# A change to a kernel

A Trainium2 kernel in raw Bass. Each change is traced through the code before it is run; then its result is given, and at the end why.

## The inputs

From the reference program:

~~~python
kernel_name = 'mk_adaln_d2_jaxref_r8_e32f8c'
~~~

The reference program's inputs, by name, type and shape:

~~~text
L0_attn_x: float32 [16, 256, 128]
L0_attn_Wq: float32 [128, 128]
L0_attn_bq: float32 [128]
L0_attn_gq: float32 [128]
L0_attn_betaq: float32 [128]
L0_attn_Wk: float32 [128, 128]
L0_attn_bk: float32 [128]
L0_attn_gk: float32 [128]
L0_attn_betak: float32 [128]
L0_attn_Wv: float32 [128, 128]
L0_attn_bv: float32 [128]
L0_attn_gv: float32 [128]
L0_attn_betav: float32 [128]
L0_attn_Wfq: float32 [128, 128]
L0_attn_bfq: float32 [128]
L0_attn_Wfk: float32 [128, 128]
L0_attn_bfk: float32 [128]
L0_attn_ga: float32 [128]
L0_attn_ba: float32 [128]
L0_attn_W1: float32 [128, 512]
L0_attn_b1: float32 [512]
L0_attn_W2: float32 [512, 128]
L0_attn_b2: float32 [128]
L0_ffn_Wqkv: float32 [6, 128, 3072]
L0_ffn_q_scale: float32 [6, 64]
L0_ffn_k_scale: float32 [6, 64]
L0_ffn_Wo: float32 [6, 1024, 128]
L0_ffn_ln_g: float32 [6, 128]
L0_ffn_ln_b: float32 [6, 128]
L0_ffn_W1: float32 [6, 128, 682]
L0_ffn_b1: float32 [6, 682]
L0_ffn_W2: float32 [6, 341, 128]
L0_ffn_b2: float32 [6, 128]
L0_c: float32 [16, 128]
L0_wmod: float32 [128, 768]
L1_attn_Wq: float32 [128, 1024]
L1_attn_Wkv: float32 [128, 128]
L1_attn_Wout: float32 [1024, 128]
L1_attn_bout: float32 [128]
L1_attn_rel_emb: float32 [32, 16]
L1_ffn_w1: float32 [128, 512]
L1_ffn_b1: float32 [512]
L1_ffn_w2: float32 [512, 128]
L1_ffn_b2: float32 [128]
L1_c: float32 [16, 128]
L1_wmod: float32 [128, 768]
~~~

## The kernel

This version passes the check below. Parts that the changes do not touch are left out, as marked.

~~~python
import concourse.bass as bass
from concourse import mybir
from contextlib import ExitStack
F32 = mybir.dt.float32
BF16 = mybir.dt.bfloat16
F32R = mybir.dt.float32r
ALU = mybir.AluOpType
ACT = mybir.ActivationFunctionType
AX = mybir.AxisListType
D = 128
NB = 16
SEQ = 256
TOK = NB * SEQ
GRP = 512
NGRP = TOK // GRP
# ... lines 16 to 25 left out
GCH = 3
# ... lines 27 to 36 left out
def three_passes(nc, out, lhs, rhs, start=True, stop=True):
    nc.tensor.matmul(out, lhs[0], rhs[0], start=start, stop=False)
    nc.tensor.matmul(out, lhs[0], rhs[1], start=False, stop=False)
    return nc.tensor.matmul(out, lhs[1], rhs[0], start=False, stop=stop)
# ... lines 41 to 50 left out
class Group:
    def __init__(self, at, loop=None, step=1, base=0, first=0):
        self.at, self.loop, self.step, self.base, self.first = at, loop, step, base, first
        self.par = at % 2
# ... lines 55 to 62 left out
    def cols(self, start=0, size=GRP):
        if self.loop is None:
            begin = (self.first + self.at) * GRP + start
            return slice(begin, begin + size)
        return bass.ds(self.loop * (GRP * self.step) + (self.at * GRP + start), size)
# ... lines 68 to 71 left out
def skewed(eng, order, steps, n=NGRP):
# ... lines 73 to 90 left out
LN_RING = 4
def spelled(order, steps, n=NGRP, first=0):
    turns = lambda name: NGRP if name == "split" else n
# ... lines 94 to 105 left out
def layernorm_modulate(nc, tag, g, dst, scale, bias, from_dram=None, residual=None, load=None, split=None,
                       n_groups=NGRP, first=0, ahead=0):
    with ExitStack() as ctx:
        sb = lambda n, s, d=F32: ctx.enter_context(nc.sbuf_tensor(tag + n, s, d))
        ps = lambda n: ctx.enter_context(nc.psum_tensor(tag + n, [128, GRP], F32))
# ... lines 111 to 117 left out
        TA = [ps(f"ta{n}") for n in range(LN_RING)]
# ... lines 119 to 123 left out
        with nc.Block() as block:
# ... lines 125 to 136 left out
            elif load:
                @block.sync
                def _(sp):
                    for n in range(NGRP):
                        load(sp, n)
            @block.tensor
            def _(pe):
                def front(u):
# ... lines 145 to 149 left out
                    for t in range(TPG):
                        last = nc.tensor.transpose(TA[u.at % LN_RING][:, t * D:(t + 1) * D], src[:, u.at % LN_RING, t, :], g.ident[:, :])
# ... lines 152 to 161 left out
            def _(dve):
                def rows(u):
                    return src[:, u.at % LN_RING] if from_dram is not None else TA[u.at % LN_RING][:, :].rearrange(
# ... lines 165 to 185 left out
                def add_residual(u):
                    for q in range(SPG):
                        here = u.cols(q * SEQ, SEQ)
                        last = nc.vector.scalar_tensor_tensor(out=g.xT[:, here], in0=g.yT[:, here], scalar=residual[:, u.seq(q)],
# ... lines 190 to 210 left out
            def _(act):
                def front(u):
                    if from_dram is None:
# ... lines 214 to 216 left out
                        nc.scalar.activation(src[:, u.at % LN_RING].rearrange("p t f -> p (t f)"), g.xT[:, u.cols()],
                                             ACT.Copy).then_inc(src_ready[u.at % LN_RING], 1)
                    else:
                        act.wait_ge(turned, u.count(1, 1))
                        nc.scalar.activation(g.xT[:, u.cols()], TA[u.at % LN_RING][:, :], ACT.Copy).then_inc(x_done, 1)
                def back(u):
                    act.wait_ge(back_done, u.count(1, 1))
                    for q in range(SPG):
                        nc.scalar.activation(dst[:, u.cols(q * SEQ, SEQ)], TB[u.par][:, q * SEQ:(q + 1) * SEQ],
# ... lines 226 to 229 left out
def layer_weights(nc, ctx):
    sb = lambda n, s, d=F32: ctx.enter_context(nc.sbuf_tensor("lw_" + n, s, d))
    parts = ("high", "low")
    return type("LayerWeights", (), dict(
# ... lines 234 to 238 left out
        w2=sb("w2", [128, GCH, D]), w2p=[sb("w2_" + n, [128, GCH, D], F32R) for n in parts], b1=sb("b1", [128, 2, GCH]),
        vec=sb("vec", [128, 3]),
        **{n: nc.alloc_semaphore("lw_" + n) for n in ("w_loaded", "w_o", "w_first", "w_low")}))
def shifted_sequence_load(sp, g, lw, first, loaded):
    sp.dma_start(lw.xs[0:64, :], g.yT[0:64, bass.ds(first, SEQ)]).then_inc(loaded, 16)
    sp.dma_start(lw.xs[64:128, 1:SEQ], g.yT[64:128, bass.ds(first, SEQ - 1)]).then_inc(loaded, 16)
def shifted_group_load(sp, g, lw, u, loaded):
    sp.dma_start(lw.fs[0:64, :], g.yT[0:64, u.cols()]).then_inc(loaded, 16)
    for q in range(SPG):
        sp.dma_start(lw.fs[64:128, q * SEQ + 1:(q + 1) * SEQ], g.yT[64:128, u.cols(q * SEQ, SEQ - 1)]).then_inc(loaded, 16)
# ... lines 249 to 266 left out
def vector_load(sp, layer, lw, n, v, loaded):
    sp.dma_start(lw.vec[:, n:n + 1], v[bass.ds(layer, 1), :].rearrange("l p -> p l")).then_inc(loaded, 16)
# ... lines 269 to 276 left out
WPARTS = NGRP - 2
WCOLS = 3 * INNER // WPARTS
class Slot:
    def __init__(self, layer, k, lead, loop=None, ahead=0):
        self.layer, self.k, self.lead, self.loop, self.tail = layer, k, lead, loop, lead == NB
# ... lines 282 to 306 left out
class LayerGroup(Group):
    def __init__(self, layer, at, loop=None, step=1):
        super().__init__(at, loop, step)
        self.layer, self.final = layer, isinstance(layer, int)
    def before(self):
        return LayerGroup(self.layer, self.at - 1, self.loop, self.step)
    def n(self, per, r, lag=0):
        return self.layer * (per * NGRP) + self.count(per, r, lag)
# ... lines 315 to 325 left out
def groups(eng, layer, multiply, closing, turn=None, norm=None, split=None):
    def step(f, *at):
        return (lambda: f(LayerGroup(layer, *at))) if f else (lambda: None)
    nothing = lambda: None
    with eng.Fori(0, (NGRP - 4) // 2) as loop:
        for n in (1, 2):
            multiply(LayerGroup(layer, n, loop, 2), step(turn, n + 2, loop, 2), step(norm, n + 1, loop, 2), step(split, n + 1, loop, 2))
    multiply(LayerGroup(layer, NGRP - 3), step(turn, NGRP - 1), step(norm, NGRP - 2), step(split, NGRP - 2))
    multiply(LayerGroup(layer, NGRP - 2), nothing, step(norm, NGRP - 1), step(split, NGRP - 1))
    if isinstance(layer, int):
        multiply(LayerGroup(layer, NGRP - 1), nothing, nothing, nothing)
    else:
        closing(LayerGroup(layer, NGRP - 1), Slot(layer, 0, 0, ahead=1), Slot(layer, 1, 0, ahead=1))
# ... lines 339 to 344 left out
LL_SEMS = (
# ... lines 346 to 352 left out
    "xn_out", "gate_done", "a_done", "gelu_done", "act_done", "down_done", "y_out")
# ... lines 354 to 365 left out
def local_layers(nc, g, w, lw):
    yT, ident, pick, maskb = g.yT, g.ident, g.pickb, g.maskb
    Y0 = PR * VW
    with ExitStack() as ctx:
        sb = lambda n, s, d=F32: ctx.enter_context(nc.sbuf_tensor("wa_" + n, s, d))
        gb = lambda n, s, d=F32: ctx.enter_context(nc.sbuf_tensor("gm_" + n, s, d))
        ps = lambda n, *s: ctx.enter_context(nc.psum_tensor("wa_" + n, [128, *s, 512], F32))
# ... lines 373 to 376 left out
        w1, w2, w2p, b1, vec = lw.w1, lw.w2, lw.w2p, lw.b1, lw.vec
# ... lines 378 to 380 left out
        xp = [sb(f"x{n}", [128, SEQ], F32R) for n in ("high", "low")]
        sq = sb("sq", [128, 2 * HG, HD])
        t1 = sb("t1", [128, 2, 2, HG, HD])
        t2 = sb("t2", [128, 2, 2, HG, HD])
        raw = sb("raw", [128, 2 * HG, 2])
        ss = sb("ss", [128, 2, 2 * HG])
        lg = sb("lg", [128, 2 * HG])
        rg = sb("rg", [128, 2, 2 * HG])
        rc = sb("rc", [128, 2 * HG])
        rn = sb("rn", [128, 2, 2 * HG])
        qT = sb("qT", [128, 2, PR, 128])
        kT = sb("kT", [128, 2, PR, WIN + SEQ])
        vt = sb("vt", [128, UPS, 2, PR, VW])
        vv = sb("vv", [128, UPS, WPT, PR, VW])
        pb = sb("pb", [128, 2, PR, 2, KEYS])
        pT = sb("pT", [128, 2, PR, 128])
        nm = sb("nm", [128, 2, 2, PR])
        rs = sb("rs", [128, 2, PR])
        on = sb("on", [128, 2, PR, 2, HD])
        oT = sb("oT", [128, 2, HEADS // 2, 128])
        st = gb("st", [128, TPG, 6])
        mv = gb("mv", [128, TPG, 2])
        rstd = gb("rstd", [128, TPG])
        varp = gb("varp", [128, TPG])
        tick = gb("tick", [128, 1])
        xn = gb("xn", [128, TPG, D])
        xnT = gb("xnT", [128, GRP])
        gp = [gb(f"x{n}", [128, 2, GRP], F32R) for n in ("high", "low")]
        gl = gb("gl", [128, 2, GRP])
        hid = gb("hid", [128, 2, GRP])
        high, low = ([gb(f"hid_{n}{j}", [128, GRP], F32R) for j in range(places)] for n, places in (("high", GCH), ("low", 2)))
# ... lines 412 to 418 stand in the diff
            @block.sync
            def _(sp):
                sp.wait_ge(s.pads, 1)
                shifted_sequence_load(sp, g, lw, 0, s.xs_ready)
                def slot(u):
                    sp.wait_ge(s.v_out, u.count(1, 0, 1))
                    for e in range(2):
                        tile = vt[:, u.k, e]
                        half = slice(64 * e, 64 * e + 64)
                        for n in range(1, WPT):
                            sp.dma_start(vv[half, u.k, n], tile[(n - 1) * WIN:(n + 1) * WIN]).then_inc(
                                v_ready[u.k], 16)
                        sp.dma_start(vv[64 * e + WIN:64 * e + 64, u.k, 0], tile[0:WIN]).then_inc(v_ready[u.k], 16)
                        if u.tile(0) == 1:
                            sp.dma_start(vv[64 * e:64 * e + WIN, u.k, 0], vt[128 - WIN:128, u.k - 2, e]).then_inc(
                                v_ready[u.k], 16)
                    if u.k == 1 and u.lead < NB - 1:
                        sp.wait_ge(s.split_done, u.sequence(4, u.lead, 4))
                        first = (u.lead + 1) * SEQ
                        shifted_sequence_load(sp, g, lw, first if u.loop is None else u.loop * SEQ + first, s.xs_ready)
                    if u.lead == 0 and u.k == 2:
                        sp.wait_ge(s.y_out, u.layer * NGRP + 1)
                        gate_value_load(sp, u.layer, lw, w, s.w1_loaded)
                    if u.lead == 1 and u.k == 0:
                        down_load(sp, u.layer, lw, w, s.w2_loaded)
                    if u.lead == 1 and u.k == 1:
                        gate_bias_load(sp, u.layer, lw, w, 0, 0, s.gated_loaded)
                        gate_bias_load(sp, u.layer, lw, w, 0, 1, s.gated_loaded)
                    if u.lead == 1 and u.k == 2:
# ... lines 448 to 458 left out
                    if u.k == 0 and u.lead == NB - 1:
                        sp.wait_ge(s.wo_out, u.layer * UPL + (SPG * UPS + 2))
                        shifted_group_load(sp, g, lw, LayerGroup(u.layer, 0), s.fs_ready)
                def whole(layer, final=False):
                    units(sp, layer, slot, NB - 3)
                    for n in (1, 2):
                        u = LayerGroup(layer, n)
                        sp.wait_ge(s.fs_turned, u.n(1, 1, 1))
                        shifted_group_load(sp, g, lw, u, s.fs_ready)
                    if not final:
                        attention_weights_load(sp, layer + 1, lw, w, s.w_loaded)
                    sp.wait_ge(s.wo_out, layer * UPL + (UPL + 2))
                    if not final:
                        output_weight_load(sp, layer + 1, wo, w, s.w_o)
                    with sp.Fori(0, NGRP - 3) as loop:
                        u = LayerGroup(layer, 3, loop)
                        sp.wait_ge(s.fs_turned, u.n(1, 1, 1))
                        shifted_group_load(sp, g, lw, u, s.fs_ready)
                    if not final:
                        sp.wait_ge(s.y_out, layer * NGRP + 2)
# ... lines 479 to 485 left out
                whole(DEPTH - 1, final=True)
            @block.tensor
            def _(pe):
# ... lines 489 to 494 left out
                def project(u, out, j):
                    T, hg = u.tile(0), u.half(0)
                    three_passes(nc, out[:, :], [x[:, T * 128:(T + 1) * 128] for x in xp],
                                 [x[:, j, hg * 512:(hg + 1) * 512] for x in wqkv]).then_inc(s.proj_done, 1)
                def keys_queries(u):
# ... lines 500 to 507 left out
                    project(u, PJ[1], 1)
                    if u.was(1):
                        pe.wait_ge(s.v_out, u.count(1, 1, 1))
                    project(u, PJ[0], 0)
                def values(u):
                    pe.wait_ge(s.rot_done, u.count(2, 0, 1))
                    project(u, PJ[0], 2)
                def front(u):
# ... lines 516 to 518 left out
                    if u.has(2):
# ... lines 520 to 532 left out
                        else:
                            pe.wait_ge(s.y_out, u.layer * NGRP + 1)
                        transposes(TA, rows(0)).then_inc(s.qk_done, 1)
                    if u.has(5):
# ... lines 537 to 542 left out
                        for j in range(PR):
                            last = nc.tensor.matmul(OB[:, 0, Y0:Y0 + 128], wo[:, PR * h + j, :], oT[:, u.tile(5), PR * h + j, :],
# ... lines 545 to 553 left out
                    if u.has(4):
# ... lines 555 to 559 left out
                        transposes(TA, lambda p: on[:, u.par(4), p].rearrange("q e d -> q (e d)")).then_inc(s.oT_done, 1)
                    if u.has(0):
                        values(u)
                def back(u):
# ... lines 564 to 590 left out
                    if u.has(3):
# ... lines 592 to 594 left out
                        for p in range(PR):
                            for n in range(WPT):
                                for e in range(2):
                                    r, q = tiles64(n, e)
                                    last = nc.tensor.matmul(OB[q, e, p * VW:(p + 1) * VW], pT[r, u.par(3), p, q],
# ... lines 600 to 602 left out
                def slot(u):
                    front(u)
                    back(u)
                def turn(u):
                    pe.wait_ge(s.fs_ready, u.n(48, 48))
                    if u.has(1):
                        pe.wait_ge(s.normed, u.n(1, 1, 1))
                    else:
                        pe.wait_ge(s.rot_done, u.layer * (2 * UPL) + 2 * UPL)
                    for t in range(TPG):
                        last = nc.tensor.transpose(NA[:, t * D:(t + 1) * D], fs[:, t * D:(t + 1) * D], ident[:, :])
                    last.then_inc(s.fs_turned, 1)
                def norm(u):
                    pe.wait_ge(s.normed, u.n(1, 1))
                    if u.has(1):
                        pe.wait_ge(s.xn_out, u.n(2, 1, 1))
                    else:
                        pe.wait_ge(s.v_out, u.layer * UPL + UPL)
                    for t in range(TPG):
                        last = nc.tensor.transpose(NX[:, t * D:(t + 1) * D], xn[:, t, :], ident[:, :])
                    last.then_inc(s.xn_turned, 1)
                def chunk(u, j):
                    r = glu_rows(j)
                    wait_chunk(pe, s.gelu_done, u, GCH, max(j - 1, 0))
                    three_passes(nc, GT[j % 2][0:r, :], [x[:, GLU + j * GW:GLU + j * GW + r] for x in w1],
                                 [x[:, u.par, :] for x in gp]).then_inc(s.gate_done, 1)
                    wait_chunk(pe, s.act_done, u, GCH, max(j - 1, 0))
                    three_passes(nc, AT[j % 2][0:r, :], [x[:, j * GW:j * GW + r] for x in w1],
                                 [x[:, u.par, :] for x in gp]).then_inc(s.a_done, 1)
                def down(u, j):
# ... lines 633 to 640 stand in the diff
                    chunk(u, 0)
# ... lines 642 to 649 stand in the diff
                    pe.wait_ge(s.xn_parts, u.n(1, 1))
                    chunk(u, 0)
                    down(u.before(), 1)
                    keys_queries(one)
                    chunk(u, 1)
                    down(u.before(), 2)
                    values(one)
                    chunk(u, 2)
                    keys_queries(two)
                    down(u, 0)
                    down(u, 1)
                    down(u, 2)
                    values(two)
                def whole(layer, final=False):
                    slot(Slot(layer, 2, 0))
                    pe.wait_ge(s.w_o, layer * 16 + 16)
                    front(Slot(layer, 3, 0))
                    with pe.Fori(0, NB - 1) as loop:
                        back(Slot(layer, 3, 0, loop))
                        for k in range(UPS - 1):
                            slot(Slot(layer, k, 1, loop))
                        front(Slot(layer, 3, 1, loop))
                    back(Slot(layer, 3, NB - 1))
                    first = LayerGroup(layer, 0)
                    turn(first)
                    slot(Slot(layer, 0, NB))
                    slot(Slot(layer, 1, NB))
                    norm(first)
                    turn(LayerGroup(layer, 1))
# ... lines 679 to 684 left out
                    norm(LayerGroup(layer, 1))
                    slot(Slot(layer, 4, NB))
                    turn(LayerGroup(layer, 2))
# ... lines 688 to 691 left out
                    if final:
                        down(LayerGroup(layer, NGRP - 1), 1)
                        down(LayerGroup(layer, NGRP - 1), 2)
# ... lines 695 to 698 left out
                whole(DEPTH - 1, final=True)
            @block.scalar
            def _(act):
# ... lines 702 to 704 left out
                def squares(u, j):
# ... lines 706 to 708 left out
                    nc.scalar.activation(sq[:, j * HG:(j + 1) * HG, :], PJ[j][:, :].rearrange(
                        "p (h d) -> p h d", h=HG), ACT.Square).then_inc(s.sq_done, 1)
                def values(u):
# ... lines 712 to 716 left out
                    nc.scalar.activation(vt[:, u.k, :, :, 0:HD], PJ[0][:, :].rearrange(
                        "p (a e d) -> p e a d", a=PR, e=2), ACT.Copy).then_inc(s.v_out, 1)
                def slot(u):
# ... lines 720 to 726 left out
                    if u.has(2):
# ... lines 728 to 734 left out
                        nc.scalar.activation(qT[:, u.par(2), :, :], TA[:, :].rearrange(
# ... lines 736 to 753 left out
                    if u.has(4):
# ... lines 755 to 757 left out
                        nc.scalar.activation(oT[:, u.tile(4), PR * u.half(4):PR * (u.half(4) + 1), :],
                                             TA[:, :].rearrange("p (a b) -> p a b", a=PR),
# ... lines 760 to 765 left out
                            act.wait_ge(s.pT_done, u.count(1, 4, 1))
                        weights(0)
                        weights(1)
                def norm(u):
                    act.wait_ge(s.xn_turned, u.n(1, 1))
                    act.wait_ge(s.xn_parts, u.n(1, 1, 1))
                    nc.scalar.activation(xnT[:, :], NX[:, :], ACT.Identity, bias=vec[:, 1:2],
                                         scale=vec[:, 0:1]).then_inc(s.xn_out, 1)
                def split(u):
                    act.wait_ge(s.xn_out, u.n(2, 1))
                    if u.has(2):
                        act.wait_ge(s.a_done, u.n(GCH, GCH, 2))
                    nc.scalar.activation(gp[0][:, u.par, :], xnT[:, :], ACT.Copy).then_inc(s.xn_out, 1)
                def gelu(u, j):
                    r = glu_rows(j)
                    act.wait_ge(s.gate_done, u.n(GCH, j + 1))
                    wait_chunk(act, s.act_done, u, GCH, max(j - 1, 0))
                    nc.scalar.activation(gl[0:r, j % 2, :], GT[j % 2][0:r, :], ACT.Gelu,
                                         bias=b1[0:r, 1, j:j + 1]).then_inc(s.gelu_done, 1)
                def hidden_high(u, j):
                    r = glu_rows(j)
                    act.wait_ge(s.act_done, u.n(GCH, j + 1))
                    if u.has(1):
                        act.wait_ge(s.down_done, u.n(GCH, j + 1, 1))
                    nc.scalar.activation(high[j][0:r, :], hid[0:r, (u.par + j) % 2, :], ACT.Copy).then_inc(s.high_done, 1)
                def weights_high(u):
                    act.wait_ge(s.proj_done, u.layer * (3 * UPL) + 3 * UPL)
                    act.wait_ge(s.w_loaded, u.layer * 48 + 96)
                    here = weight_columns(u)
                    full, hi = (x[:, :, :].rearrange("p t n -> p (t n)") for x in (lw.wqkv_full, wqkv[0]))
# ... lines 796 to 801 stand in the diff
                    gelu(u, 1)
                    norm_next()
# ... lines 804 to 814 stand in the diff
                    values(one)
                    gelu(u, 2)
                    hidden_high(u, 2)
                    nc.scalar.preload_act_table_set("natural_log_exp_and_others")
                    slot(two)
                def whole(layer, final=False):
                    units(act, layer, slot, NB - 2)
                    first = LayerGroup(layer, 0)
                    slot(Slot(layer, 0, NB))
                    slot(Slot(layer, 1, NB))
                    split(first)
                    slot(Slot(layer, 2, NB))
                    nc.scalar.preload_act_table_set("gelu_and_others")
                    gelu(first, 0)
                    slot(Slot(layer, 3, NB))
                    gelu(first, 1)
                    norm(LayerGroup(layer, 1))
                    split(LayerGroup(layer, 1))
# ... lines 833 to 840 stand in the diff
                    whole(layer)
                whole(DEPTH - 1, final=True)
            @block.vector
            def _(dve):
                nc.vector.memset(xs[:, 0:1], 0.0).then_inc(s.pads, 1)
                nc.vector.memset(fs[:, :], 0.0)
                nc.vector.memset(kT[:, :, :, 0:WIN], 0.0)
                nc.vector.memset(oT[:, 1, PR:2 * PR, :], 0.0).then_inc(s.wo_out, 2)
                nc.vector.memset(vt[:, :, :, :, HD:VW], 1.0)
                nc.vector.memset(raw[:, :, 1], 1e-24)
                nc.vector.memset(vv[0:WIN, 0:2, 0, :, :], 0.0)
                nc.vector.memset(tick[:, :], 0.0).then_inc(s.y_out, 1)
                nc.vector.memset(vv[64:64 + WIN, 0:2, 0, :, :], 0.0).then_inc(s.pads, 1)
                dve.wait_ge(s.w_loaded, 48)
                def make_tables(made):
                    for t in range(2):
                        nc.vector.tensor_tensor(ctab[:, t, :, :], g.cbase[:, t, :, :], scb[:, :, :], ALU.mult)
                        nc.vector.tensor_tensor(stab[:, t, :, 32:64], g.sbase[:, t, :, 0:32], scb[:, :, 32:64], ALU.mult)
                        last = nc.vector.tensor_tensor(stab[:, t, :, 0:32], g.sbase[:, t, :, 32:64],
                                                       scb[:, :, 0:32], ALU.mult)
                    last.then_inc(s.tables, 1)
                    dve.wait_ge(s.tables, made)
                make_tables(1)
                def rotate(u, j):
                    b, T = u.par(0), u.tile(0)
                    x = PJ[j][:, :].rearrange("p (h d) -> p h d", h=HG)
                    table = lambda t: t[:, T, j, :].unsqueeze(1).broadcast_to((128, HG, HD))
                    dve.wait_ge(s.sq_done, u.count(2, 0, 1 + j))
                    if u.was(2):
                        dve.wait_ge(s.qk_done, u.count(2, 2, 2 - j))
# ... lines 871 to 893 left out
                def slot(u, between=None):
                    if u.has(0):
                        rotate(u, 0)
                    if u.has(5):
# ... lines 898 to 900 left out
                        nc.vector.tensor_tensor(yT[:, col], OB[:, 0, Y0:Y0 + 128], yT[:, col], ALU.add).then_inc(s.wo_out, 1)
# ... lines 902 to 913 left out
                    ov = OB[:, :, 0:PR * VW].rearrange("p e (a d) -> p e a d", a=PR)
# ... lines 915 to 928 left out
                rows = NA[:, :].rearrange("p (t f) -> p t f", t=TPG)
# ... lines 930 to 941 left out
                    dve.wait_ge(s.aggr, u.n(1, 1))
                    if u.has(1):
                        dve.wait_ge(s.rstd, u.n(1, 1, 1))
                    nc.vector.tensor_scalar(varp[:, :], mv[:, :, 1], EPS, None, ALU.add).then_inc(s.varp, 1)
                def norm(u):
                    dve.wait_ge(s.rstd, u.n(1, 1))
                    if u.has(1):
                        dve.wait_ge(s.xn_turned, u.n(1, 1, 1))
                    for t in range(TPG):
                        last = nc.vector.tensor_scalar(xn[:, t, :], rows[:, t, :], mv[:, t, 0:1],
                                                       rstd[:, t:t + 1], ALU.subtract, ALU.mult)
                    last.then_inc(s.normed, 1)
                def scale_shift(u):
                    dve.wait_ge(s.gated_loaded, u.layer * (16 * GATED_LOADS) + 16 * GATED_LOADS)
                    dve.wait_ge(s.xn_turned, u.n(1, 1))
                    nc.vector.tensor_scalar(xnT[:, :], NX[:, :], vec[:, 0:1], vec[:, 1:2], ALU.mult,
                                            ALU.add).then_inc(s.xn_out, 1)
                def split(u):
                    dve.wait_ge(s.xn_out, u.n(2, 2))
                    nc.vector.tensor_tensor(gp[1][:, u.par, :], xnT[:, :], gp[0][:, u.par, :].bitcast(F32),
                                            ALU.subtract).then_inc(s.xn_parts, 1)
                def gated(u, j):
                    r = glu_rows(j)
                    dve.wait_ge(s.gelu_done, u.n(GCH, j + 1))
                    dve.wait_ge(s.a_done, u.n(GCH, j + 1))
                    if j == 2 or u.at > 0:
                        dve.wait_ge(s.low_done, u.n(GCH, j - 1))
                    nc.vector.scalar_tensor_tensor(
                        out=hid[0:r, (u.par + j) % 2, :], in0=AT[j % 2][0:r, :], scalar=b1[0:r, 0, j:j + 1],
# ... lines 971 to 986 stand in the diff
                def closing(u, one, two):
                    gated(u, 0)
                    rotate(one, 0)
                    rotate(one, 1)
                    gated(u, 1)
                    close(u.before())
                    sums(one)
                    clamp(one)
                    gated(u, 2)
                    rotate(two, 0)
                    close(u)
                    rotate(two, 1)
                    newton(two)
                    sums(two)
                    clamp(two)
                def whole(layer, final=False):
                    units(dve, layer, slot, NB - 2)
                    first, second = LayerGroup(layer, 0), LayerGroup(layer, 1)
                    slot(Slot(layer, 0, NB))
                    turn(first)
                    slot(Slot(layer, 1, NB), lambda: norm(first))
                    scale_shift(first)
                    split(first)
                    slot(Slot(layer, 2, NB))
                    turn(second)
                    slot(Slot(layer, 3, NB))
                    norm(second)
                    slot(Slot(layer, 4, NB))
                    gated(first, 0)
                    gated(first, 1)
                    turn(LayerGroup(layer, 2))
# ... lines 1018 to 1020 left out
                    if final:
                        close(LayerGroup(layer, NGRP - 1))
# ... lines 1023 to 1026 left out
                whole(DEPTH - 1, final=True)
            @block.gpsimd
            def _(pool):
# ... lines 1030 to 1037 left out
                def slot(u):
# ... lines 1039 to 1072 left out
                    if u.lead == NB - 1 and u.k < 2:
                        rows, part = (GW, slice(0, GCH - 1)) if u.k == 0 else (glu_rows(GCH - 1), slice(GCH - 1, GCH))
                        pool.wait_ge(s.w2_loaded, u.layer * 32 + 32)
                        nc.gpsimd.tensor_tensor(w2p[0][0:rows, part, :], w2[0:rows, part, :], g.zero[0:rows].unsqueeze(2).broadcast_to(
                            (rows, part.stop - part.start, D)), ALU.add).then_inc(s.w2_high, 1)
                        pool.wait_ge(s.w2_high, 2 * u.layer + u.k + 1)
                        nc.gpsimd.tensor_tensor(w2p[1][0:rows, part, :], w2[0:rows, part, :], w2p[0][0:rows, part, :].bitcast(F32),
                                                ALU.subtract).then_inc(s.w2_low, 1)
                    if u.lead == 1 and u.k == 3:
                        pool.wait_ge(s.w1_high, u.layer + 1)
                        nc.gpsimd.tensor_tensor(w1[1][:, :], lw.w1_full[:, :], w1[0][:, :].bitcast(F32),
                                                ALU.subtract).then_inc(s.w1_low, 1)
                full, hi, lo = (x[:, :, :].rearrange("p t n -> p (t n)") for x in (lw.wqkv_full, *wqkv))
                def split_weights(u):
                    here = weight_columns(u)
                    done = u.layer * WPARTS + u.at
                    pool.wait_ge(s.w_high, done if u.loop is None else done + u.loop * 2)
                    nc.gpsimd.tensor_tensor(lo[:, here], full[:, here], hi[:, here].bitcast(F32),
                                            ALU.subtract).then_inc(s.w_low, 1)
                def turn(u):
                    pool.wait_ge(s.varp, u.n(1, 1))
                    if u.has(1):
                        pool.wait_ge(s.normed, u.n(1, 1, 1))
                    nc.gpsimd.tensor_tensor(rstd[:, :], varp[:, :], g.mhalf[:, 0:TPG], ALU.pow).then_inc(s.rstd, 1)
                def hidden_low(u, j):
                    r = glu_rows(j)
                    pool.wait_ge(s.high_done, u.n(GCH, j + 1))
                    if j == 2 or u.at > 0:
                        pool.wait_ge(s.down_done, u.n(GCH, j - 1))
                    nc.gpsimd.tensor_tensor(low[(u.par + j) % 2][0:r, :], hid[0:r, (u.par + j) % 2, :], high[j][0:r, :].bitcast(F32),
                                            ALU.subtract).then_inc(s.low_done, 1)
                def multiply(u, turn_later, norm_next, split_next):
                    hidden_low(u.before(), 2)
# ... lines 1106 to 1113 stand in the diff
                    hidden_low(u, 0)
                    slot(one)
                    hidden_low(u, 1)
                    hidden_low(u, 2)
                    slot(two)
                def whole(layer, final=False):
                    units(pool, layer, slot, NB - 3)
                    slot(Slot(layer, 0, NB))
                    turn(LayerGroup(layer, 0))
                    turn(LayerGroup(layer, 1))
                    hidden_low(LayerGroup(layer, 0), 0)
                    turn(LayerGroup(layer, 2))
                    hidden_low(LayerGroup(layer, 0), 1)
                    groups(pool, layer, multiply, closing, turn)
                    if final:
                        hidden_low(LayerGroup(layer, NGRP - 1), 2)
                split_input(0, 32, 1)
                slot(Slot(0, 0, 0))
                slot(Slot(0, 1, 0))
                with pool.Fori(0, DEPTH - 1) as layer:
                    whole(layer)
                whole(DEPTH - 1, final=True)
def standing(eng, sem, u, lag=0, per=1):
    if 0 <= u.at - lag < NGRP:
        eng.wait_ge(sem, per * (u.at - lag + 1))
def vacated(eng, u, *readers):
    for sem, lag, *per in readers:
        if 0 <= u.at - lag < NGRP:
            standing(eng, sem, u, lag, *per)
            return
# ... lines 1144 to 1150 left out
class LinearWeights:
    def __init__(self, nc, ctx, w):
# ... lines 1153 to 1155 left out
        self.vec = sb("vec", [128, 11])
# ... lines 1157 to 1164 left out
        self.pairs += [(self.vec[:, n:n + 1], v.unsqueeze(1)) for n, v in enumerate(
# ... lines 1166 to 1172 left out
def linear_attention(nc, g, w, lw, later):
    yT, ident = g.yT, g.ident
    with ExitStack() as ctx:
        sb = lambda n, s, d=F32: ctx.enter_context(nc.sbuf_tensor("la_" + n, s, d))
        ps = lambda n: ctx.enter_context(nc.psum_tensor("la_" + n, [128, GRP], F32))
        sem = phase_semaphores(nc, ctx, "la_", [lw.loaded])
        aT = g.aT
        wqkv, wf, vec, gvb, hmask, hsel, hprobe, hselT = lw.wqkv, lw.wf, lw.vec, lw.gvb, lw.hmask, lw.hsel, lw.hprobe, lw.hselT
# ... lines 1181 to 1210 left out
        PJ, RW, CL = [bank[2], bank[4], bank[1]], [bank[7], bank[3], bank[5]], [bank[1], bank[0]]
        FT, ND = [bank[0], bank[1]], [bank[2], bank[0]]
        LG, TK, TS, KV, AN = bank[6], bank[4], bank[6], bank[4], bank[1]
        names = ("pads pk0_t pk0_ready logits_done mx_done nm_done exp_done tot_done rc_done sct_turned sct_out pkw_done "
                 "kv_done ks_done kvx_done num0_done num1_done dn_done rdn_done ao_done stats_qk aggr_qk varp_qk rstd_qk "
                 "stats_v aggr_v varp_v rstd_v neg_v v_normed vt_scaled vt_ready probe_done plus1 pk_turned stats2 aggr2 "
                 "varp2 rstd2_done neg2_done an_done an_turned a_out y_out").split()
# ... lines 1218 to 1225 left out
        with nc.Block() as block:
# ... lines 1227 to 1231 left out
            def _(pe):
# ... lines 1233 to 1237 left out
                def project(n):
                    def step(u):
# ... lines 1240 to 1243 left out
                        nc.tensor.matmul(PJ[n][:, :], wqkv[:, n, :], yT[:, u.cols()], start=True,
# ... lines 1245 to 1325 left out
            def _(act):
                act.wait_ge(lw.loaded, ALL_LOADED)
                nc.scalar.activation(pk0[:, :], vec[:, 8:9], ACT.Tanh).then_inc(s.pk0_t, 1)
                def project(n):
                    def step(u):
                        standing(act, projected[n], u)
                        standing(act, rowed[n], u, 2)
                        nc.scalar.activation(col[:, u.par, n, :], PJ[n][:, :], ACT.Identity,
                                             bias=vec[:, n:n + 1]).then_inc(col_out[n], 1)
                    return step
                def queries(u):
# ... lines 1337 to 1339 left out
                    for q in range(SPG):
                        nc.scalar.activation(qk[:, u.par, 0, q * SEQ:(q + 1) * SEQ], CL[0][:, q * SEQ:(q + 1) * SEQ],
                                             ACT.Identity, bias=vec[:, 4:5], scale=vec[:, 3:4],
                                             accum_out=qsum[:, u.par, q:q + 1]).then_inc(qk_out[0], 1)
                def keys(u):
# ... lines 1345 to 1347 left out
                    nc.scalar.activation(qk[:, u.par, 1, :], CL[1][:, :], ACT.Identity, bias=vec[:, 6:7],
                                         scale=vec[:, 5:6]).then_inc(qk_out[1], 1)
                def feature(n):
                    def step(u):
# ... lines 1352 to 1355 left out
                        nc.scalar.activation(phi[:, u.par, n, :], FT[n][:, :], ACT.Tanh,
                                             bias=vec[:, 7 + n:8 + n]).then_inc(tanh_done[n], 1)
# ... lines 1358 to 1380 left out
                def finish(u):
                    standing(act, s.an_turned, u)
                    nc.scalar.activation(aT[:, u.cols()], AN[:, :], ACT.Identity, bias=vec[:, 10:11],
                                         scale=vec[:, 9:10]).then_inc(s.a_out, 1)
# ... lines 1385 to 1522 left out
            def _(pool):
# ... lines 1524 to 1555 left out
                def residual(u):
                    standing(pool, s.a_out, u)
                    nc.gpsimd.tensor_tensor(yT[:, u.cols()], yT[:, u.cols()], aT[:, u.cols()], ALU.add).then_inc(s.y_out, 1)
# ... lines 1559 to 1561 left out
class NetworkWeights:
    def __init__(self, nc, ctx, tag, zero, src, w1_d, b1_d, w2_d, b2_d):
        sb = lambda n, s, d=F32: ctx.enter_context(nc.sbuf_tensor(tag + n, s, d))
        parts = ("high", "low")
# ... lines 1566 to 1571 left out
        self.w2p = [sb("w2_" + n, [128, MCH, D], F32R) for n in parts]
# ... lines 1573 to 1584 left out
    def split(self, pool, n, out_done, per=SPG):
        nc = self.nc
        if n == NGRP - 2:
# ... lines 1588 to 1591 left out
        if n == NGRP - 1:
# ... lines 1593 to 1602 left out
        if n == 3:
            nc.gpsimd.tensor_tensor(self.w2p[0][:, :, :], self.w2[:, :, :], self.zero.unsqueeze(2).broadcast_to((128, MCH, D)),
                                    ALU.add).then_inc(self.w2_split, 1)
        if n == 4:
            pool.wait_ge(self.w2_split, 1)
            nc.gpsimd.tensor_tensor(self.w2p[1][:, :, :], self.w2[:, :, :], self.w2p[0][:, :, :].bitcast(F32),
                                    ALU.subtract).then_inc(self.w2_split, 1)
def plain_mlp(nc, tag, g, src, nw, gate, skip=None, out_d=None):
    xT, ident = g.xT, g.ident
    with ExitStack() as ctx:
        sb = lambda n, s, d=F32: ctx.enter_context(nc.sbuf_tensor(tag + n, s, d))
        ps = lambda n: ctx.enter_context(nc.psum_tensor(tag + n, [128, GRP], F32))
        sem = phase_semaphores(nc, ctx, tag, [nw.loaded, nw.w1_split, nw.w2_split, nw.x_split])
        b1, b2, w1p, w2p = nw.b1, nw.b2, nw.w1p, nw.w2p
        loaded, w1_split, w2_split, x_split = nw.loaded, nw.w1_split, nw.w2_split, nw.x_split
        parts = ("high", "low")
# ... lines 1619 to 1625 left out
        Y = [ps("y0"), ps("y1")]
# ... lines 1627 to 1632 left out
        with nc.Block() as block:
            if out_d is not None:
                @block.sync
                def _(sp):
# ... lines 1637 to 1643 left out
                    for sem_ in stored:
                        sp.wait_ge(sem_, 16 * (NGRP // 2))
            @block.tensor
            def _(pe):
                pe.wait_ge(w1_split, 2)
                def up(u):
                    pe.wait_ge(x_split, u.count(2, 2))
                    for j in range(MCH):
                        if u.has(1):
                            pe.wait_ge(gelu_done, u.count(MCH, j + 1, 1))
                        three_passes(nc, H[j][:, :], [x[:, j * 128:(j + 1) * 128] for x in w1p],
                                     [x[:, u.par, :] for x in xp]).then_inc(up_done, 1)
                def down(u):
# ... lines 1657 to 1659 left out
                    for j in range(MCH):
                        pe.wait_ge(low_done, u.count(MCH, j + 1))
                        last = three_passes(nc, Y[u.par][:, :], [x[:, j, :] for x in w2p],
# ... lines 1663 to 1687 left out
            def _(dve):
# ... lines 1689 to 1695 left out
                def down(u):
                    dve.wait_ge(down_done, u.count(1, 1))
                    ring_wait(dve, x_out, u, 1)
                    if skip is None:
                        nc.vector.tensor_scalar(sm[:, u.par, :], Y[u.par][:, :], b2[:, 0:1], None,
                                                ALU.add).then_inc(sum_done, 1)
                    else:
                        nc.vector.scalar_tensor_tensor(out=sm[:, u.par, :], in0=Y[u.par][:, :], scalar=b2[:, 0:1],
                                                       in1=skip[:, u.cols()], op0=ALU.add,
# ... lines 1705 to 1708 left out
                    for q in range(SPG):
                        here = u.cols(q * SEQ, SEQ)
# ... lines 1711 to 1725 left out
            def _(pool):
                def up(u):
# ... lines 1728 to 1730 left out
                    nc.gpsimd.tensor_tensor(xp[0][:, u.par, :], src[:, u.cols()], g.zero.broadcast_to((128, GRP)),
                                            ALU.add).then_inc(x_split, 1)
                    pool.wait_ge(x_split, u.count(2, 1))
                    nc.gpsimd.tensor_tensor(xp[1][:, u.par, :], src[:, u.cols()], xp[0][:, u.par, :].bitcast(F32),
                                            ALU.subtract).then_inc(x_split, 1)
                spelled(order, {"up": up})
class PairSlot:
# ... lines 1738 to 1754 left out
    def cols(self, lag, further=0):
        first = (self.lead + (self.k - lag) // self.UPS + further) * GRP
        return slice(first, first + GRP) if self.loop is None else bass.ds(self.loop * GRP + first, GRP)
    def seq(self, lag, q, further=0):
        first = (self.lead + (self.k - lag) // self.UPS + further) * SPG + q
# ... lines 1760 to 1768 left out
class MultiqueryWeights:
    def __init__(self, nc, ctx, g, w):
        sb = lambda n, s, d=F32: ctx.enter_context(nc.sbuf_tensor("mq_" + n, s, d))
        self.nc, self.g, self.w = nc, g, w
        parts = ("high", "low")
# ... lines 1774 to 1799 left out
    def split(self, pool, n, out_done):
# ... lines 1801 to 1811 left out
        if n == 4:
            pool.wait_ge(out_done, SPG)
            nc.gpsimd.tensor_tensor(self.hp[0][:, 0:GRP], self.g.yT[:, 0:GRP], zero.broadcast_to((128, GRP)),
                                    ALU.add).then_inc(self.h_split, 1)
        if n == 5:
            pool.wait_ge(self.h_split, 1)
            nc.gpsimd.tensor_tensor(self.hp[1][:, 0:GRP], self.g.yT[:, 0:GRP], self.hp[0][:, 0:GRP].bitcast(F32),
                                    ALU.subtract).then_inc(self.h_split, 1)
class BlockNorm:
# ... lines 1821 to 1829 left out
    def runs(self, u):
        return not u.tail and (u.lead < NGRP - 1 if self.further > 0 else u.lead > 0)
    def n(self, u):
        return u.blocks(1, 0, 1 if self.further > 0 else 0)
    def before(self, u):
        return u.lead > (0 if self.further > 0 else 1) or u.loop is not None
    def last(self, u):
        return u.blocks(1, 0, 0 if self.further > 0 else -1)
    def cols(self, u):
        return u.cols(0, self.further)
def multiquery_attention(nc, g, w, mw, network, residual, norm_in, norm_out):
    xT, hT, ident = g.xT, g.yT, g.ident
    BLOCKS = [slice(0, 128), slice(128, 384)]
    BIAS = [slice(128, 256), slice(0, 256)]
    with ExitStack() as ctx:
        sb = lambda n, s, d=F32: ctx.enter_context(nc.sbuf_tensor("mq_" + n, s, d))
        ps = lambda n: ctx.enter_context(nc.psum_tensor("mq_" + n, [128, 512], F32))
# ... lines 1847 to 1873 left out
        def run(eng, slot, looped):
# ... lines 1875 to 1879 left out
            if looped == NGRP - 2:
                for k in range(BLOCK_UNITS):
                    slot(PairSlot(k, NGRP - 1))
            for k in range(TAIL):
                slot(PairSlot(k, NGRP, tail=True))
        with nc.Block() as block:
            @block.gpsimd
            def _(pool):
# ... lines 1888 to 1890 left out
                def split_low(here, high):
                    pool.wait_ge(s.h_split, high)
                    nc.gpsimd.tensor_tensor(hp[1][:, here], hT[:, here], hp[0][:, here].bitcast(F32),
                                            ALU.subtract).then_inc(s.h_split, 1)
                def deviation(u, n):
                    pool.wait_ge(n.aggr, n.n(u))
                    if n.before(u):
# ... lines 1898 to 1901 left out
                def slot(u):
# ... lines 1903 to 1911 left out
                    if u.k == 12 and enter.runs(u):
                        pool.wait_ge(enter.out_done, enter.n(u))
                        split_high(u.cols(0, 1))
                    if u.k == 13 and enter.runs(u):
                        split_low(u.cols(0, 1), u.blocks(2, 0, 3))
# ... lines 1917 to 1920 left out
                run(pool, slot, NGRP - 2)
            @block.tensor
            def _(pe):
# ... lines 1924 to 1936 left out
                def slot(u):
# ... lines 1938 to 1946 left out
                    if u.has(0) and u.half(0) == 0:
                        if u.k == 0:
# ... lines 1949 to 1954 left out
                            nc.tensor.matmul(PO[:, :], wkk[:, :, :].rearrange("p a b -> p (a b)"),
                                             hT[:, u.cols(0)], start=True, stop=True).then_inc(s.k_done, 1)
# ... lines 1957 to 1959 left out
                        three_passes(nc, PQ[:, :], [x[:, j * 128:(j + 1) * 128] for x in wqp],
                                     [x[:, u.cols(0)] for x in hp]).then_inc(s.q_done, 1)
# ... lines 1962 to 1990 left out
                    if u.k == 2 and not u.tail:
                        pe.wait_ge(s.k_out, u.blocks(1, 0, 1))
                        nc.tensor.matmul(PO[:, :], wv[:, :, :].rearrange("p a b -> p (a b)"), hT[:, u.cols(0)], start=True,
# ... lines 1994 to 2019 left out
                run(pe, slot, NGRP - 2)
            @block.scalar
            def _(act):
                def source(u, n):
                    if n.before(u):
                        act.wait_ge(n.turned, n.last(u))
                    nc.scalar.activation(n.src.rearrange("p a b -> p (a b)"), xT[:, n.cols(u)], ACT.Copy).then_inc(n.src_ready, 1)
# ... lines 2027 to 2076 left out
                run(act, slot, NGRP - 2)
            @block.vector
            def _(dve):
# ... lines 2080 to 2098 left out
                def normalise(u, n):
                    dve.wait_ge(n.rstd_done, n.n(u))
                    if n.before(u):
# ... lines 2102 to 2106 left out
                def slot(u):
# ... lines 2108 to 2137 left out
                    if u.has(7) and u.half(7) == 1 and u.pair(7) == HEADS // 2 - 1:
# ... lines 2139 to 2145 left out
                        nc.vector.tensor_tensor(xT[:, u.cols(7)], xT[:, u.cols(7)], yo[:, :], ALU.add).then_inc(s.x_out, 1)
# ... lines 2147 to 2156 left out
                run(dve, slot, NGRP - 2)
# ... lines 2158 to 2249 left out
def build(nc, a, out):
    with ExitStack() as ctx:
        sb = lambda n, s, d=F32: ctx.enter_context(nc.sbuf_tensor(n, s, d))
        g = type("Shared", (), dict(
            xT=sb("xT", [128, TOK]), yT=sb("yT", [128, TOK]),
# ... lines 2255 to 2269 left out
        with ExitStack() as outer:
            g.aT = outer.enter_context(nc.sbuf_tensor("aT", [128, TOK], F32))
            network = NetworkWeights(nc, outer, "m0_", g.zero, g.aT, w.W1, w.b1, w.W2, w.b2)
            with ExitStack() as inner:
                linear = LinearWeights(nc, inner, w)
                def load(sp, n):
                    linear.load(sp, n)
                    if n == NGRP - 1:
                        bias_store(sp, g, scratch)
                layernorm_modulate(nc, "n0_", g, g.yT, mod(0, 1), mod(0, 0), from_dram=first_input, load=load)
                linear_attention(nc, g, w, linear, network)
            plain_mlp(nc, "m0_", g, g.aT, network, mod(0, 2), skip=g.yT)
        early.close()
        w = pick("L0_ffn_")
        with ExitStack() as outer:
            lw = layer_weights(nc, outer)
            layernorm_modulate(nc, "n1_", g, g.yT, mod(0, 4), mod(0, 3), load=lambda sp, n: first_weights_load(sp, n, lw, w),
# ... lines 2287 to 2290 left out
        with ExitStack() as outer:
            network = NetworkWeights(nc, outer, "m1_", g.zero, g.yT, last.w1, last.b1, last.w2, last.b2)
            with ExitStack() as inner:
# ... lines 2294 to 2299 left out
                layernorm_modulate(nc, "n2_", g, g.yT, mod(1, 1), mod(1, 0), residual=mod(0, 5), load=load, split=mw.split, n_groups=1, ahead=2)
                multiquery_attention(nc, g, w, mw, network, mod(0, 5), (mod(1, 1), mod(1, 0)), (mod(1, 4), mod(1, 3)))
            def split(pool, n, out_done):
                if n < 2:
                    network.split(pool, NGRP - 2 + n, None)
            layernorm_modulate(nc, "n3_", g, g.yT, mod(1, 4), mod(1, 3), split=split, n_groups=1, first=NGRP - 1)
            plain_mlp(nc, "m1_", g, g.yT, network, mod(1, 5), out_d=out)
# ... lines 2307 to 2351 left out
~~~

## The check

Each version is built for the chip and then run in the instruction-level simulator with its race detector on. The run must end, and the outputs must be finite and agree with the reference within bounds. A version can fail by a data race, a semaphore race, a deadlock, NaN or inf, wrong values, a read of memory that it has not written, or a refusal by the build. The simulator fills memory that was never written with NaN and refuses most reads of bytes that still belong to an earlier tile. The race detector takes semaphore waits and drains, with what follows from them, as order. Queue order serves between TensorE's matmuls and transposes, except in the row-tile case below; on another engine it does not order a compute instruction's write after an earlier compute instruction's read, whatever the distance. It also counts as data races, when nothing orders them, two engines on one PSUM bank and 32-partition quadrant, reads included; two matmuls from different row tiles of one tiling mode into one bank and quadrant; and two Pool instructions in which different Q7 cores both read or both write the same 16 partitions, the cores being counted from each operand's start partition. A wait on an engine's compute instruction covers its earlier compute instructions. Most reads of SBUF or PSUM bytes last written under another tensor's name are refused, padding included.

## Change 1, to the kernel above

~~~diff
--- before.py
+++ after.py
@@ -412,7 +412,7 @@
         PJ = [ps("pj0"), ps("pj1")]
         TA, TB = ps("ta"), ps("tb")
         SC, OB = ps("sc", 2), ps("ob", 2)
-        NA, NX, Y = PJ[1], PJ[0], TA
+        NA, NX, Y = PJ[1], PJ[0], [TA, OB[:, 0]]
         GT = [SC[:, 0], TB]
         AT = [SC[:, 1], OB[:, 1]]
         with nc.Block() as block:
@@ -633,8 +633,8 @@
                     r = glu_rows(j)
                     pe.wait_ge(s.low_done, u.n(GCH, j + 1))
                     if j == 0 and u.at > 0:
-                        pe.wait_ge(s.y_out, u.n(1, 1))
-                    three_passes(nc, Y[:, :], [x[0:r, j, :] for x in w2p], [high[j][0:r, :], low[(u.par + j) % 2][0:r, :]],
+                        pe.wait_ge(s.y_out, u.n(1, 0))
+                    three_passes(nc, Y[u.par][:, :], [x[0:r, j, :] for x in w2p], [high[j][0:r, :], low[(u.par + j) % 2][0:r, :]],
                                  start=(j == 0), stop=(j == GCH - 1)).then_inc(s.down_done, 1)
                 def multiply(u, turn_later, norm_next, split_next):
                     pe.wait_ge(s.xn_parts, u.n(1, 1))
@@ -642,8 +642,8 @@
                     down(u.before(), 1)
                     chunk(u, 1)
                     norm_next()
+                    turn_later()
                     down(u.before(), 2)
-                    turn_later()
                     chunk(u, 2)
                     down(u, 0)
                 def closing(u, one, two):
@@ -796,6 +796,7 @@
                     nc.scalar.activation(hi[:, here], full[:, here], ACT.Copy).then_inc(s.w_high, 1)
                 def multiply(u, turn_later, norm_next, split_next):
                     gelu(u, 0)
+                    hidden_high(u.before(), 2)
                     if 1 <= u.at <= NGRP - 2 and not u.final:
                         weights_high(u)
                     hidden_high(u, 0)
@@ -804,11 +805,11 @@
                     split_next()
                     hidden_high(u, 1)
                     gelu(u, 2)
-                    hidden_high(u, 2)
                 def closing(u, one, two):
                     gelu(u, 0)
                     squares(one, 0)
                     squares(one, 1)
+                    hidden_high(u.before(), 2)
                     hidden_high(u, 0)
                     gelu(u, 1)
                     hidden_high(u, 1)
@@ -833,8 +834,9 @@
                     hidden_high(first, 0)
                     hidden_high(first, 1)
                     gelu(first, 2)
-                    hidden_high(first, 2)
                     groups(act, layer, multiply, closing, None, norm, split)
+                    if final:
+                        hidden_high(LayerGroup(layer, NGRP - 1), 2)
                 slot(Slot(0, 0, 0))
                 slot(Slot(0, 1, 0))
                 with act.Fori(0, DEPTH - 1) as layer:
@@ -971,16 +973,16 @@
                         in1=gl[0:r, j % 2, :], op0=ALU.add, op1=ALU.mult).then_inc(s.act_done, 1)
                 def close(u):
                     dve.wait_ge(s.down_done, u.n(GCH, GCH))
-                    nc.vector.scalar_tensor_tensor(out=yT[:, u.cols()], in0=Y[:, :], scalar=vec[:, 2:3],
+                    nc.vector.scalar_tensor_tensor(out=yT[:, u.cols()], in0=Y[u.par][:, :], scalar=vec[:, 2:3],
                                                    in1=yT[:, u.cols()], op0=ALU.add, op1=ALU.add).then_inc(s.y_out, 1)
                 def multiply(u, turn_later, norm_next, split_next):
                     gated(u, 0)
                     norm_next()
                     gated(u, 1)
-                    close(u.before())
+                    turn_later()
                     split_next()
                     gated(u, 2)
-                    turn_later()
+                    close(u.before())
                     if u.at == NGRP - 2 and not u.final:
                         dve.wait_ge(s.w_loaded, u.layer * 48 + 96)
                         make_tables(u.layer + 2)
@@ -1106,8 +1108,8 @@
                     hidden_low(u, 0)
                     if 1 <= u.at <= NGRP - 2 and not u.final:
                         split_weights(u)
+                    turn_later()
                     hidden_low(u, 1)
-                    turn_later()
                 def closing(u, one, two):
                     hidden_low(u.before(), 2)
                     split_input(0, one.sequence(32, 0, 32), one.sequence(4, 0, 1))
~~~

### Trace

1. Diff, in order.
 - `Y` becomes `[TA, OB[:, 0]]`, two PSUM banks.
 - PE `down` waits `y_out >= u.n(1, 0)` instead of `u.n(1, 1)` and writes `Y[u.par]`.
 - PE `multiply`: `turn_later()` goes before `down(u.before(), 2)`.
 - ACT `multiply`: `hidden_high(u, 2)` leaves the end; `hidden_high(u.before(), 2)` follows `gelu(u, 0)` (buffers `high[2]`, `hid`; semaphore `high_done`).
 - ACT `closing`: `hidden_high(u.before(), 2)` is put after `squares(one, 0)` and `squares(one, 1)`.
 - ACT `whole`: `hidden_high(first, 2)` is removed; for `final`, group 7's is added at the end.
 - DVE `close` reads `Y[u.par]`; in `multiply`, `turn_later` moves up and `close(u.before())` moves down.
 - Pool `multiply`: `turn_later()` goes before `hidden_low(u, 1)`.

2. Y banks and the `y_out` count. NGRP = 4096/512 = 8. The `tick` memset gives `y_out` its first 1. In layer 0, `down(group 2, 0)` now waits for 2, which is close(0); group 2 reuses `Y[0]` = TA, last read by close(0). `down(group 3, 0)` waits for 3, which is close(1), for OB[:, 0]. Group 7 waits for 7, which is close(5). Is any group's bank reused before its close? No; the count matches a ring of two.

3. Does group 1 write OB[:, 0] while DVE still reads attention data there? Its `y_out >= 1` wait adds nothing. But `down` waits `low_done` for (1,0). That follows Pool's `hidden_low`, which follows `high_done`, then `act_done` from DVE's `gated(1, 0)`, after all tail slots on DVE. A wait covers that engine's earlier instructions, so the `wo_out` adds that read OB are ordered. Leaving the layer, `transposes(TA, rows(0))` waits `y_out >= u.layer * NGRP + 1`, so close(7) has read OB[:, 0] before attention writes it again. AT[1] is OB[:, 1], a different bank. The Trainium skill's PSUM page counts collisions by bank and quadrant, so PE on one Y and DVE on the other do not collide. Accumulation uses `start=(j == 0)`, one open group per bank.

4. DVE `turn(u+2)` now sits nearer to `norm(u+1)`, which reads `mv` and NA. Is a later write of `mv` ordered after those reads? `turn` depends on `fs_turned`, incremented by PE after it waited `normed` for u+1. That semaphore path carries the order. The `varp` write waits for the previous `rstd`. Ordered.

5. ACT `hidden_high(p, 2)`, p = u-1, overwrites `high[2]` that PE read in `down(p-1, 2)`. The text of `has` is left out; does a looped `before()` with `at` = 0 lose the wait on `down_done`? Take p = 2, u = 3. `gelu(3, 0)` on ACT has already waited `gate_done` for (3,0). PE's `chunk(3, 0)` stands after `down(1, 2)` in its stream, and matmuls complete in program order. The write is ordered whichever way `has` answers.

6. Steady trip u = 3, searched for a cycle. PE: chunk(3,0), down(2,1), chunk(3,1), norm(4), turn(5), down(2,2), chunk(3,2), down(3,0). ACT: gelu(3,0), high(2,2), weights_high(3) (not in the final layer), high(3,0), gelu(3,1), norm(4), split(4), high(3,1), gelu(3,2). DVE: gated(3,0), norm(4), gated(3,1), turn(5), split(4), gated(3,2), close(2). Pool: low(2,2), low(3,0), split_weights(3) (not in the final layer), turn(5), low(3,1).
 low(2,2) needs high(2,2), which comes after gelu(3,0), which needs only chunk(3,0). gated(3,1) needs low(2,2). turn(5) on Pool needs DVE's turn, which needs gated(3,1) and nothing from low(3,1). close(2) needs down(2,2). Every arrow points backward, so steady trips run.

7. First trip u = 1: `high(0,2)` is issued after `gelu(1, 0)`, replacing the removed `hidden_high(first, 2)`. `gated(first, 2)` supplies its `act_done`; exactly where is left out. No group is lost: the final layer adds (7,2). In non-final layers group 7's (7,2) comes from `closing`, whose `hidden_high(u, 2)` stays.

8. Closing, u = 7, in every non-final layer. ACT now runs `gelu(u, 0)`, `squares(one, 0)`, `squares(one, 1)`, `hidden_high(u.before(), 2)`. `squares` reads `PJ[j]`, which PE fills in `keys_queries(one)` through `project`, incrementing `proj_done`. (The wait inside `squares` is in left-out lines, but the read of PJ must follow that matmul.)
 PE: `chunk(u, 0)`, `down(u.before(), 1)`, `keys_queries(one)`. `project` reads `xp`, the split of the next layer's first sequence. Who writes it? Pool's closing runs
 `hidden_low(u.before(), 2)`
 `split_input(0, one.sequence(32, 0, 32), one.sequence(4, 0, 1))`
 in that order; at the start Pool likewise runs `split_input(0, 32, 1)` before any slot.
 Its body is left out, but its arguments carry the 32 per sequence of `xs_ready` loads and the four per sequence of `split_done`, so it produces the halves that `project` multiplies.

9. Can Pool reach that split? `hidden_low(6, 2)` begins with `pool.wait_ge(s.high_done, u.n(GCH, j + 1))`, in layer 0 the value 6·3 + 3 = 21. Before the change ACT issued `hidden_high(6, 2)` at the end of `multiply(6)`, so 21 arrived before closing. After it, the increment to 21 comes from the line behind the two `squares`; `multiply(6)` issues only `hidden_high(5, 2)` plus (6,0) and (6,1), leaving `high_done` at 20.
 The circle: Pool waits for `high_done` 21; ACT stands at `squares(one, 0)` for PJ[0]; PE stands at `keys_queries(one)` for the split of `xp`; the split stands behind Pool's wait.

10. Does another increment open it? `high_done` is incremented only in ACT's `hidden_high`, so nothing else can supply 21. DVE cannot help: after `gated(7, 0)` it enters `rotate(one, 0)`, which waits `sq_done`, from the same blocked ACT. If the split were not awaited by PE, old `xp` contents would be multiplied, which the passing order does not allow for.

11. Weighing: the Y ring, the reordered `turn` and the steady loop hold. The closing group has a four-way wait that no schedule avoids, met at the end of layer 0. The lines not seen are the waits in `squares`, `keys_queries` and `split_input`, each required by the data flow. The forecast is a hang in the first layer's closing.

Verdict before the run: it deadlocks (chance of passing: 4 in 100).

### Result

The version deadlocked.

~~~text
DeadlockException: Deadlock detected!
simulate(): machine quiescent with 8 timeline(s) still parked — deadlock:
  Core 0: PE waits for PL, PL waits for ACT, ACT waits for PE.
  The program has branches, so an instruction said to be still to come may never run.
  Core 0: PE is stuck at I-16058 (FusedRegOps, just before kernel.py:38): ll_split_done (Sem123) is 64 and must be >= 66. PL I-10503 (TensorTensor, kernel.py:1035) adds 1 on each pass of its loop, and PL is stuck in that loop at I-11047; 27 more instructions would add to it.
  Core 0: PL is stuck at I-11047 (EventSemaphore, just before kernel.py:1104): ll_high_done (Sem112) is 20 and must be >= 21. ACT I-7822 (Activation, kernel.py:790) adds 1 on each pass of its loop, and ACT is stuck in that loop at I-8072; 35 more instructions would add to it.
  Core 0: ACT is stuck at I-8072 (Activation, kernel.py:709): ll_proj_done (Sem125) is 192 and must be >= 194. PE I-4215 (Matmult, kernel.py:40) adds 1 on each pass of its loop, and PE is stuck in that loop at I-16058; 41 more instructions would add to it.
  Core 0: SP is stuck at I-3910 (DMACopy, kernel.py:429): ll_v_out (Sem118) is 64 and must be >= 65. ACT I-7165 (Activation, kernel.py:717) adds 1 on each pass of its loop, and ACT is stuck in that loop at I-8072; 21 more instructions would add to it.
  Core 0: DVE is stuck at I-9714 (TensorTensor, kernel.py:873): ll_sq_done (Sem127) is 128 and must be >= 129
~~~

## Trying a fix

Steps 8 and 9 found this: `ll_high_done` is 20 of the 21 that Pool needs; behind Pool stands `ll_split_done` at 64 of PE's 66, and behind PE `ll_proj_done` at 192 of ACT's 194. ACT must issue `hidden_high(u.before(), 2)` ahead of both `squares`, as its `multiply` already does.

~~~diff
--- before.py
+++ after.py
@@ -808,7 +808,7 @@
                 def closing(u, one, two):
                     gelu(u, 0)
+                    hidden_high(u.before(), 2)
                     squares(one, 0)
                     squares(one, 1)
-                    hidden_high(u.before(), 2)
                     hidden_high(u, 0)
                     gelu(u, 1)
~~~

Group 6's last high part now needs only `gated(6, 2)` and `down(5, 2)`, both issued in `multiply(6)`. Pool then reaches `split_input`, PE projects and ACT squares. The order of high parts, and so every count, stays. Left-out waits, and group 1's first write of `OB[:, 0]`, remain risks that the hang could hide in later layers; the printed semaphore paths cover them, so a pass is likely. Chance of passing: 88 in 100.

The patched version passed the check.

The pass confirms that issuing group 6's high part ahead of both `squares` cures the hang; the patched version was not run on a chip. Only the head start of `squares` over that call is given up. "as its `multiply` already does" is loose at best: that body has no `squares`. "needs only" omits `gelu(7, 0)`, which stands ahead. "the printed semaphore paths cover them" cannot hold for left-out waits, a guess.

## Why change 1 failed

The rule comes from the code and the message: an in-order engine cannot issue an increment that stands behind its own blocked wait. The Trainium skill gives ScalarE a strict FIFO queue and lists unsatisfiable semaphore waits as a hang cause, so a chip would hang too (not run). In the passing kernel `hidden_high(u, 2)` ended ACT's `multiply`, so group 6's increment was issued before `closing`, ahead of both `squares`.

The trace in hindsight. The forecast was right. Steps 8 and 9 decided it, and the wait of Pool, ACT and PE is as they gave it. Step 11 miscounts: it calls the wait four-way, while the message and step 9's circle hold three engines. Step 6 says that `gelu(3, 0)` "needs only chunk(3,0)", though `gelu` also calls `wait_chunk` on `act_done`, whose text is left out; the passing run shows no cycle there.

Steps 8 and 11 inferred the waits in `squares` and `keys_queries` and the work of `split_input` from left-out lines. The message confirms the two waits through `ll_proj_done` and `ll_split_done` and shows Pool as the engine that adds to `ll_split_done`; it shows no wait inside `split_input`. Step 7 left the place of `gated(first, 2)` unseen, and step 5 the text of `has`.

The failing run got past layer 0's steady groups. The patched version, which keeps the two-bank `Y` and the moved `turn_later` calls, passed, so the orderings of steps 2 to 5 and the absence of a cycle in step 6 stand in the simulator.

To carry over. When a call that increments a semaphore is deferred from the end of one loop body into the next, check every successor body, the closing one included: the call must stand before any wait on its engine that depends, through other engines, on that increment.
